# A change to a kernel

A Trainium2 kernel in raw Bass. Each change is traced through the code before it is run; then its result is given, and at the end why.

## The inputs

From the reference program:

~~~python
kernel_name = 'mk_seq_preln_d2_jaxref_r8_4b84d8'
~~~

The reference program's inputs, by name, type and shape:

~~~text
L0_attn_in_features: float32 [16, 256, 128]
L0_attn_Wq: float32 [128, 128]
L0_attn_Wk: float32 [128, 128]
L0_attn_Wv: float32 [128, 128]
L0_attn_Wo: float32 [128, 128]
L0_ffn_router_w: float32 [128, 8]
L0_ffn_router_b: float32 [8]
L0_ffn_w1: float32 [8, 128, 512]
L0_ffn_b1: float32 [8, 512]
L0_ffn_w2: float32 [8, 512, 128]
L0_ffn_b2: float32 [8, 128]
L1_attn_wq: float32 [64, 128]
L1_attn_wk: float32 [64, 128]
L1_attn_wv: float32 [64, 128]
L1_attn_wo: float32 [128, 64]
L1_ffn_w_gate: float32 [128, 8]
L1_ffn_b_gate: float32 [8]
L1_ffn_W1: float32 [8, 128, 512]
L1_ffn_b1: float32 [8, 512]
L1_ffn_W2: float32 [8, 512, 128]
L1_ffn_b2: float32 [8, 128]
~~~

## The kernel

This version passes the check below. Parts that the changes do not touch are left out, as marked.

~~~python
import concourse.bass as bass
from concourse import mybir
from concourse.alu_op_type import AluOpType as ALU
from contextlib import ExitStack
F32 = mybir.dt.float32
BF16 = mybir.dt.bfloat16
I32 = mybir.dt.int32
ACT = mybir.ActivationFunctionType
AX = mybir.AxisListType
P = 128
NSEQ, S, D = 16, 256, 128
TPS = S // P
NT = NSEQ * TPS
H, DH = 16, 8
NQ = H // 4
EPS = 1e-5
NPART = 3
KS = NPART * NPART * DH
KM = KS + NPART
MASKED = -1e30
def counts(value):
    return not isinstance(value, int) or value > 0
def value(eng, v):
    return v if isinstance(v, int) else eng.to_reg(v)
def load_inputs(nc, t, dram):
    with ExitStack() as ctx:
        loaded = ctx.enter_context(nc.semaphore("loaded"))
        iota_base = ctx.enter_context(nc.semaphore("iota_base"))
        zeroed = ctx.enter_context(nc.semaphore("zeroed"))
# ... lines 30 to 32 left out
        def _(sp):
            n = 0
            for half in range(2):
                tiles = slice(half * NT // 2, (half + 1) * NT // 2)
                sp.dma_start(t["x"][:, tiles, :], dram["x"].rearrange("(t p) d -> p t d", p=P)[:, tiles, :]).then_inc(x_loaded[half], 16)
            for name in ("wq0", "wk0", "wv0", "wo0", "wr0", "wr1", "wq1", "wkv1", "wo1", "cst", "tri", "ids"):
                sp.dma_start(t[name][:], dram[name]).then_inc(loaded, 16)
                n += 1
            for name in ("br0", "br1"):
                sp.dma_start(t[name][:], dram[name].to_broadcast([P, E])).then_inc(loaded, 16)
                n += 1
            for name in ("b2r0", "b2r1"):
                sp.dma_start(t[name][:].rearrange("p e d -> p (e d)"), dram[name].to_broadcast([P, E * D])).then_inc(loaded, 16)
                n += 1
            sp.wait_ge(loaded, 16 * n)
            sp.dma_start(t["wpack0"][:], dram["wpack0"]).then_inc(t["packs_loaded"], 16)
        @block.gpsimd
        def _(pool):
# ... lines 51 to 66 stand in the diff
        def _(dve):
            for n, vaug in enumerate(t["vaug"]):
                nc.vector.memset(vaug[:], 0.0).then_inc(zeroed, 1)
                dve.wait_ge(zeroed, n + 1)
                nc.vector.memset(vaug[:, :, :, DH:DH + 1], 1.0)
            nc.vector.memset(t["eps"][:], EPS)
# ... lines 73 to 78 left out
            nc.vector.tensor_copy(t["before"][:], t["tri"][:, 0:P])
            nc.vector.tensor_copy(t["onesb"][:], t["tri"][:, P:2 * P])
def norm_scales(nc, t):
    with ExitStack() as ctx:
# ... lines 83 to 89 left out
        def _(dve):
            nc.vector.tensor_tensor(mean[:], me, mo, ALU.add)
            nc.vector.tensor_tensor(tmp[:, 0, :], me, mo, ALU.subtract)
            nc.vector.tensor_tensor(tmp[:, 1, :], m2e, m2o, ALU.add).then_inc(step, 1)
# ... lines 94 to 98 left out
            nc.vector.scalar_tensor_tensor(out=tmp[:, 3, :], in0=tmp[:, 1, :], scalar=1.0 / D, in1=tmp[:, 2, :],
                                           op0=ALU.mult, op1=ALU.add).then_inc(var_ready, 1)
# ... lines 101 to 103 left out
        def _(act):
            act.wait_ge(var_ready, 1)
            nc.scalar.activation(tmp[:, 4, :], tmp[:, 3, :], ACT.Sqrt, bias=t["eps"][:]).then_inc(std_ready, 1)
# ... lines 107 to 112 stand in the diff
        def sb(name, shape, dt):
            return ctx.enter_context(nc.sbuf_tensor(name, shape, dt))
# ... lines 115 to 121 stand in the diff
        mres = sb("mres", [P, TPS, H], F32)
        mpad = sb("mpad", [P, TPS, P], BF16)
        mparts = mpad[:, :, 0:NPART * H].rearrange("p s (a h) -> p s a h", h=H)
        mT = sb("mT", [NPART * H, S], BF16)
        pT = [sb(f"pT{u}", [P, 3 * 512], F32) for u in range(NQ)]
# ... lines 127 to 132 stand in the diff
        max_ps = ctx.enter_context(nc.psum_tensor("max_ps", [P, 2, 512], F32))
        sc_ps = ctx.enter_context(nc.psum_tensor("sc_ps", [P, 3, 512], F32))
        av_ps = ctx.enter_context(nc.psum_tensor("av_ps", [P, 512], F32))
        mix_ps = ctx.enter_context(nc.psum_tensor("mix_ps", [P, 2, 512], F32))
        xn_ready, xnT_done, xnT_ready = sem("xn_ready"), sem("xnT_done"), sem("xnT_ready")
        qk_done, part1_ready, resid_ready = sem("qk_done"), sem("part1_ready"), sem("resid_ready")
        part2_ready, parts_ready = sem("part2_ready"), sem("parts_ready")
        parts_stored = [sem(f"parts_stored{i}") for i in range(2)]
        stack_loaded = [sem(f"stack_loaded{i}") for i in range(NB)]
        def transfers(c, r, n, k):
            return (c + (n - r)) * (k * 16 // n)
        unit_done, unit_reduced = sem("unit_done"), sem("unit_reduced")
# ... lines 145 to 151 stand in the diff
        def unit_heads(k):
            return (0, 4 * k, 4) if k < 4 else (1, 2 * (k - 4), 2)
        block = ctx.enter_context(nc.Block())
# ... lines 155 to 164 stand in the diff
        @block.tensor
        def _(pe):
            def transpose_x(c, r, reduced):
                pe.wait_ge(xn_ready, c + 1)
                if reduced is not None:
                    pe.wait_ge(unit_reduced, reduced)
                elif c > 0:
                    pe.wait_ge(xnT_ready, c)
                for s in range(TPS):
                    last = nc.tensor.transpose(max_ps[:, 0, s * P:(s + 1) * P], xn[:, s, :], ident[:])
                last.then_inc(xnT_done, 1)
            def project_qk(c, r, reduced):
                pe.wait_ge(xnT_ready, c + 1)
                if reduced is not None:
# ... lines 179 to 186 stand in the diff
                    pe.wait_ge(v_ready, c)
# ... lines 188 to 194 stand in the diff
                if k == 0:
                    pe.wait_ge(stack_loaded[r], transfers(c, r, NB, LD))
                    if counts(c):
                        pe.wait_ge(mT_ready, c)
                if k in (0, 2):
                    pe.wait_ge(xnT_ready, projected)
                if k in (1, 3):
                    pe.wait_ge(resid_ready, projected)
                if counts(c * NU + k - 1):
                    pe.wait_ge(unit_reduced, c * NU + k - 1)
                s, h0, n = unit_heads(k)
                keys = P * (s + 1)
                bank = max_ps[:, k % 2, :].rearrange("p (h k) -> p h k", k=keys)
                nc.tensor.matmul(bank[:, :, keys - P:keys], identb[:], t["mask_qk"][:, 0:n, :],
                                 start=True, stop=False, skip_group_check=True)
                for j in range(n):
                    last = nc.tensor.matmul(bank[:, j, :], qst[r][0:KS, h0 + j, s * P:(s + 1) * P],
                                            kst[r][0:KS, h0 + j, 0:keys], start=False, stop=True, skip_group_check=True)
                last.then_inc(unit_done, 1)
            def transpose_max(c):
                pe.wait_ge(mparts_ready, c + 1)
                out = max_ps[:, 0, :].bitcast(BF16)
                for s in range(TPS):
                    last = nc.tensor.transpose(out[:, s * P:(s + 1) * P], mpad[:, s, :], identb[:])
                last.then_inc(mT_done, 1)
            def scores(c, r, u):
                if u == 0:
                    pe.wait_ge(stack_loaded[r], transfers(c, r, NB, LD))
                    pe.wait_ge(mrows_loaded, (c + 1) * 16)
                if counts(c * NQ + u):
                    pe.wait_ge(probs_ready, c * NQ + u)
# ... lines 226 to 243 stand in the diff
                    u, j = h // 4, h % 4
# ... lines 245 to 251 stand in the diff
                    col = (u % 2) * S
                    rows = slice(32 * j, 32 * j + 32)
                    nc.tensor.matmul(av_ps[rows, col:col + S], vaug[r % 2][:, 0, h, :], pT[u][:, j * S:(j + 1) * S],
                                     start=True, stop=False, tile_position=(0, 32 * j))
                    last = nc.tensor.matmul(av_ps[rows, col + P:col + S], vaug[r % 2][:, 1, h, :],
                                            pT[u][:, 4 * S + j * P:4 * S + (j + 1) * P], start=False, stop=True,
                                            tile_position=(0, 32 * j))
                    if j == 3:
                        last.then_inc(av_done, 1)
            def transpose_o(c, r):
                pe.wait_ge(oT_ready, 2 * (c + 1))
# ... lines 263 to 266 left out
                for s in range(TPS):
                    for u in range(NQ):
                        last = nc.tensor.transpose(mix_ps[:, s, u * P:(u + 1) * P], oT[r % 2][:, u, s * P:(s + 1) * P], ident[:])
                last.then_inc(o_done, 1)
            def t_v(c):
                return c + 2 if not isinstance(c, int) else min(c + 2, NSEQ)
            def transpose_on(c):
                pe.wait_ge(on_ready, c + 1)
                for s in range(TPS):
                    last = nc.tensor.transpose(mix_ps[:, 0, s * P:(s + 1) * P], on[:, s, :], ident[:])
                last.then_inc(onT_done, 1)
            def project_out(c):
                pe.wait_ge(onT_ready, c + 1)
                for s in range(TPS):
                    last = nc.tensor.matmul(mix_ps[:, 0, S + s * P:S + (s + 1) * P], onT[:, s * P:(s + 1) * P],
# ... lines 282 to 301 stand in the diff
                    values(b - 1, before, range(14, 15))
                next_units(0)
                if s4:
# ... lines 305 to 314 stand in the diff
                scores(b, r, 1)
                values(b, r, range(0, 2))
                next_units(3)
                values(b, r, range(2, 4))
                next_units(4)
                scores(b, r, 2)
                next_units(5)
                values(b, r, range(4, 6))
                next_units(6)
                values(b, r, range(6, 8))
                next_units(7)
                scores(b, r, 3)
                if s4:
                    transpose_on(b - 1)
                next_units(8, 9)
                values(b, r, range(8, 10))
                next_units(10, 11)
                values(b, r, range(10, 12))
                if s2:
                    project_v(b + 1, after, b)
                if s4:
                    project_out(b - 1)
# ... lines 337 to 340 left out
                project_out(b)
            run(pe, body, prologue, tail)
        @block.scalar
# ... lines 344 to 354 stand in the diff
                    act.wait_ge(parts_stored[1 - r % 2], transfers(c - 1, 1 - r % 2, 2, WR))
                nc.scalar.copy(parts[:, :, 0, :], max_ps[:, 1, :].rearrange("p (w s) -> p w s", w=2)).then_inc(part1_ready, 1)
            def copy_mT(c, r):
                act.wait_ge(mT_done, c + 1)
                if counts(c * 16):
# ... lines 360 to 367 stand in the diff
                if counts((c - 1) * NQ + u + 1):
                    act.wait_ge(av_done, (c - 1) * NQ + u + 1)
                nc.scalar.activation(pT[u][:], sc_ps[:].rearrange("p a s -> p (a s)"), ACT.Exp,
                                     scale=float(DH) ** -0.5).then_inc(probs_ready, 1)
            def copy_onT(c):
                act.wait_ge(onT_done, c + 1)
                if counts(c):
# ... lines 375 to 390 stand in the diff
                if s4:
                    copy_onT(b - 1)
                if s2:
                    copy_mT(b + 1, (r + 1) % NB)
            def tail(b, r):
                copy_onT(b)
            run(act, body, prologue, tail)
        @block.vector
        def _(dve):
            def normalise(c):
                if counts(c):
                    dve.wait_ge(xnT_done, c)
                for s in range(TPS):
                    i = c * TPS + s
                    last = nc.vector.tensor_scalar(xn[:, s, :], x[:, bass.ds(i, 1), :].rearrange("p a d -> p (a d)"),
                                                   mean[:, bass.ds(i, 1)], rstd[:, bass.ds(i, 1)], ALU.subtract, ALU.mult)
                last.then_inc(xn_ready, 1)
            def residual(c):
                dve.wait_ge(part1_ready, c + 1)
                if counts(c):
                    dve.wait_ge(parts_ready, c)
                nc.vector.tensor_tensor(resid[:], max_ps[:, 1, :].rearrange("p (w s) -> p w s", w=2), parts[:, :, 0, :],
                                        ALU.subtract).then_inc(resid_ready, 1)
                dve.wait_ge(resid_ready, c + 1)
                nc.vector.tensor_copy(parts[:, :, 1, :], resid[:]).then_inc(part2_ready, 1)
            def take_v(c, r):
                dve.wait_ge(v_done, c + 1)
                if counts(NQ * (c - 1)):
                    dve.wait_ge(av_done, NQ * (c - 1))
                nc.vector.tensor_copy(vaug[r % 2][:, :, :, 0:DH].rearrange("p s h d -> p (s h) d"),
                                      mix_ps[:, 1, 0:S].rearrange("p (g d) -> p g d", d=DH)).then_inc(v_ready, 1)
            def reduce_unit(c, k):
                dve.wait_ge(unit_done, c * NU + k + 1)
# ... lines 424 to 429 left out
                nc.vector.reduce_max(mx[:, s, h0:h0 + n], max_ps[:, k % 2, :].rearrange("p (h k) -> p h k", h=n),
                                     axis=AX.X).then_inc(unit_reduced, 1)
            def split_max(c):
                dve.wait_ge(unit_reduced, NU * (c + 1))
# ... lines 434 to 439 left out
                dve.wait_ge(msplit, 3 * c + 2)
                nc.vector.tensor_copy(mparts[:, :, 1, :], mres[:]).then_inc(msplit, 1)
                dve.wait_ge(msplit, 3 * c + 3)
# ... lines 443 to 449 stand in the diff
            def normalise_o(c):
                dve.wait_ge(o_done, c + 1)
                o = mix_ps[:].rearrange("p s (h r) -> p s h r", r=32)
# ... lines 453 to 460 left out
            def add_x(c):
                dve.wait_ge(out_done, c + 1)
                xs = x[:, bass.ds(c * TPS, TPS), :].rearrange("p s d -> p (s d)")
                nc.vector.tensor_tensor(xs, mix_ps[:, 0, S:2 * S], xs, ALU.add).then_inc(x_added, 1)
                dve.wait_ge(x_added, c + 1)
                for s in range(TPS):
                    last = nc.vector.bn_stats(t["stats"][:, bass.ds(c * TPS + s, 1), :], x[:, bass.ds(c * TPS + s, 1), :])
# ... lines 468 to 474 stand in the diff
                for k in range(NU):
                    reduce_unit(0, k)
                split_max(0)
            def body(b, r, s1=True, s2=True, s4=True):
                def next_units(*ks):
                    if s2:
# ... lines 481 to 492 stand in the diff
                take_oT(b, r, 0)
                next_units(7, 8, 9, 10, 11)
                if s2:
                    split_max(b + 1)
                    take_v(b + 1, (r + 1) % NB)
                if s4:
                    add_x(b - 1)
# ... lines 500 to 503 left out
            run(dve, body, prologue, tail)
        @block.gpsimd
        def _(pool):
            def other_parts(c):
# ... lines 508 to 519 stand in the diff
            def store_parts(c, r):
                p = r % 2
                ready, readers = value(sp, c + 1), value(sp, transfers(c - 2, (r - 2) % NB, NB, LD))
                sp.wait_ge(parts_ready, ready)
                if counts(readers):
                    sp.wait_ge(stack_loaded[(r - 2) % NB], readers)
                sp.dma_start(scratch[p].rearrange("w a d h s -> (d h) (w a) s"), parts[:].rearrange("p w a s -> p (w a) s")
                             ).then_inc(parts_stored[p], 16)
            def load_stack(c, r):
                p = r % 2
                stored, read = value(sp, transfers(c, p, 2, WR)), value(sp, NQ * (c - 3))
                sp.wait_ge(parts_stored[p], stored)
                if counts(read):
                    sp.wait_ge(scores_done, read)
                for i in range(NPART):
                    rows = slice(NPART * i * DH, NPART * (i + 1) * DH)
                    sp.dma_start(kst[r][rows, :, :], scratch[p][1].rearrange("a d h s -> (a d) (h s)")).then_inc(stack_loaded[r], 16)
                for i in range(NPART):
                    for a in range(NPART):
                        rows = slice((NPART * i + a) * DH, (NPART * i + a + 1) * DH)
                        sp.dma_start(qst[r][rows, :, :], scratch[p][0, i].rearrange("d h s -> d (h s)")).then_inc(stack_loaded[r], 16)
            cleared = t["queue"].rearrange("(c p r) d -> c p (r d)", c=NSEQ, p=P)
            def clear_queue(c):
                sp.dma_start(cleared[bass.ds(c, 1), :, :].rearrange("a p f -> p (a f)"), t["nothing"][:]).then_inc(t["queue_cleared"], 16)
            def prologue():
                for c in range(2):
                    store_parts(c, c)
                    load_stack(c, c)
            def body(b, r, s1=True, s2=True, s4=True):
                if s1:
                    store_parts(b + 2, (r + 2) % NB)
                    load_stack(b + 2, (r + 2) % NB)
                clear_queue(b)
            run(sp, body, prologue, lambda b, r: None)
E, FF = 8, 512
FC = FF // P
RT = 2 * P
PK = 2 * FF + FC
NOWHERE = 1 << 20
# ... lines 559 to 563 left out
def route(nc, t, slots, w):
# ... lines 565 to 572 left out
    with ExitStack() as ctx:
        def sb(name, shape, dt):
            return ctx.enter_context(nc.sbuf_tensor(f"{name}_{w}", shape, dt))
        def ps(name, shape):
            return ctx.enter_context(nc.psum_tensor(f"{name}_{w}", shape, F32))
        def sem(name):
            return ctx.enter_context(nc.semaphore(name))
# ... lines 580 to 596 left out
        scattered = sem("scattered")
        xr_ready, both_ready, xT_done, xT_ready = sem("xr_ready"), sem("both_ready"), sem("xT_done"), sem("xT_ready")
        lg_done, lg_read, picked, ranked, rank_read = sem("lg_done"), sem("lg_read"), sem("picked"), sem("ranked"), sem("rank_read")
        seated, gate_in, gate_exp, step = sem("seated"), sem("gate_in"), sem("gate_exp"), sem("step")
# ... lines 601 to 604 left out
        def _(dve):
# ... lines 606 to 610 left out
            def normalise(g):
                par = g
                nc.vector.tensor_copy(xr[par][:, :, :, D:D + 1].bitcast(I32).rearrange("p t k a -> p t (k a)"),
                                      t["ids"][:, g * GT:(g + 1) * GT, 0:slots])
                for k in range(GT):
                    i = g * GT + k
                    nc.vector.tensor_scalar(xr[par][:, k, 0, 0:D], x[:, i, :], mean[:, i:i + 1], rstd[:, i:i + 1],
                                            ALU.subtract, ALU.mult).then_inc(xr_ready, 1)
# ... lines 619 to 639 left out
            def seat(g):
# ... lines 641 to 644 left out
                nc.vector.tensor_tensor(filled[:], rank_ps[:, J, :], filled[:], ALU.add).then_inc(rank_read, 1)
# ... lines 646 to 649 left out
            dve.wait_ge(t["queue_cleared"], 16 * NSEQ)
# ... lines 651 to 696 left out
        def _(act):
            for g in range(NG):
                for h in range(2):
# ... lines 700 to 703 left out
                    nc.scalar.copy(xrT[h][:], xT_ps[h][:]).then_inc(xT_ready, 1)
                if slots == 2:
                    act.wait_ge(xr_ready, GT * (g + 1))
                    nc.scalar.copy(xr[g][:, :, 1, 0:D], xr[g][:, :, 0, 0:D]).then_inc(both_ready, 1)
# ... lines 708 to 713 left out
        def _(pe):
# ... lines 715 to 731 left out
            def rank(g):
# ... lines 733 to 736 left out
                nc.tensor.matmul(rank_ps[:].rearrange("p j e -> p (j e)"), t["before"][:], pick[:].rearrange("p j e -> p (j e)"),
                                 start=True, stop=False, skip_group_check=True)
                for j in range(J):
                    last = nc.tensor.matmul(rank_ps[:, j + 1:J + 1, :], t["onesb"][:],
                                            pick[:, j:j + 1, :].to_broadcast([P, J - j, E]), start=False, stop=(j == J - 1),
                                            skip_group_check=True)
# ... lines 743 to 749 left out
        def _(pool):
            pool.wait_ge(t["queue_cleared"], 16 * NSEQ)
# ... lines 752 to 762 left out
def experts(nc, t, slots, w, ys):
    NTL, pads, tidx, queue = n_tiles(slots), t["pads"], t["tidx"], t["queue"]
    ident, wpack = t["ident"], t[f"wpack{w}"]
    with ExitStack() as ctx:
        def sb(name, shape, n=2, dt=F32):
            return [ctx.enter_context(nc.sbuf_tensor(f"{name}{i}_{w}", shape, dt)) for i in range(n)]
        def ps(name, shape):
            return ctx.enter_context(nc.psum_tensor(f"{name}_{w}", shape, F32))
        def sem(name):
            return ctx.enter_context(nc.semaphore(name))
# ... lines 773 to 779 left out
        xt_loaded = [sem(f"xt_loaded{i}") for i in range(4)]
        y_stored = [sem(f"y_stored{i}") for i in range(2)]
        xT_done, xT_ready, w1_ready, w2_ready = sem("xT_done"), sem("xT_ready"), sem("w1_ready"), sem("w2_ready")
        go_ready = sem("go_ready")
        h_done, hT_ready, y_done, y_ready = sem("h_done"), sem("hT_ready"), sem("y_done"), sem("y_ready")
# ... lines 785 to 798 left out
        def _(pool):
# ... lines 800 to 809 left out
            def body(i, r):
                if has(i - 2):
                    scatter(i - 2, r % 2, (r + 2) % 4)
# ... lines 813 to 816 left out
        def _(sp):
            def load(i, r):
                row = sp.value_load(tidx[0:1, 1, bass.ds(i, 1)], min_val=0, max_val=E * CAP - RT)
                free = value(sp, i - 3)
                if counts(free):
                    sp.wait_ge(xT_done, free)
                    sp.wait_ge(go_ready, free)
# ... lines 824 to 827 left out
            def body(i, r):
                if has(i + 3):
                    load(i + 3, (r + 3) % 4)
            run(sp, body)
        @block.vector
        def _(dve):
# ... lines 834 to 858 left out
            def take_y(i, par):
# ... lines 860 to 864 left out
                nc.vector.tensor_tensor(yt[par][:], y_ps[par][:, 0:RT].rearrange("p (s d) -> p s d", d=D), bias,
                                        ALU.add).then_inc(y_ready, 1)
# ... lines 867 to 869 left out
            def body(i, r):
                par = r % 2
                if has(i + 1):
                    copy_w1(i + 1, 1 - par)
                    take_xT(i + 1, 1 - par)
                if has(i - 1):
                    take_go(i - 1, (r - 1) % 4)
                if has(i - 2):
                    take_y(i - 2, par)
                if has(i):
                    copy_w2(i, par)
            run(dve, body)
        @block.scalar
        def _(act):
# ... lines 884 to 891 left out
            def body(i, r):
                par = r % 2
                if has(i):
                    relu(i, par)
            run(act, body)
        @block.tensor
        def _(pe):
# ... lines 899 to 925 left out
            def body(i, r):
                par = r % 2
                first = isinstance(i, int) and i == 0
                if first:
                    hidden(i, par)
                if has(i + 1):
                    transpose_in(i + 1, (r + 1) % 4)
                if has(i) and not first:
                    hidden(i, par)
                if has(i - 1):
                    second(i - 1, 1 - par)
            run(pe, body)
def combine(nc, t, slots, w, ys, out=None):
# ... lines 939 to 944 left out
    with ExitStack() as ctx:
# ... lines 946 to 951 left out
        def _(sp):
            for c in range(NCH):
                for k in range(slots):
                    sp.dma_start(back[:, k, c * CT:(c + 1) * CT, :], ys_v[k, c]).then_inc(loaded[c], 16)
            if out is not None:
                for c in range(NCH):
                    sp.wait_ge(added[slots - 1], (c + 1) * CT)
                    sp.dma_start(out_v[c], x[:, c * CT:(c + 1) * CT, :]).then_inc(stored, 16)
                sp.wait_ge(stored, 16 * NCH)
        if slots == 2:
# ... lines 962 to 968 left out
            def _(pool):
                for j in range(NT):
                    pool.wait_ge(weighed, j + 1)
                    nc.gpsimd.tensor_tensor(x[:, j, :], back[:, 0, j, :], x[:, j, :], ALU.add).then_inc(added[0], 1)
        @block.vector
        def _(dve):
            for i in range(NT + 1):
                if i < NT:
# ... lines 977 to 980 left out
                    nc.vector.scalar_tensor_tensor(out=x[:, i, :], in0=back[:, slots - 1, i, :], scalar=gates[:, slots - 1, i:i + 1],
                                                   in1=x[:, i, :], op0=ALU.mult, op1=ALU.add).then_inc(added[slots - 1], 1)
# ... lines 983 to 985 left out
DL = 64
def linear_attention(nc, t, dram):
    x, mean, rstd, ident = t["x"], t["mean"], t["rstd"], t["ident"]
    LAST = 4
    with ExitStack() as ctx:
        def sb(name, shape):
            return [ctx.enter_context(nc.sbuf_tensor(f"{name}{i}", shape, F32)) for i in range(2)]
        def ps(name, shape):
            return ctx.enter_context(nc.psum_tensor(name, shape, F32))
        def sem(name):
            return ctx.enter_context(nc.semaphore(name))
        xn, xnT, kv = sb("lxn", [P, TPS, D]), sb("lxnT", [D, S]), sb("lkv", [P, TPS, 2 * DL])
# ... lines 998 to 1002 left out
        zeroed, xn_ready, x_done, xnT_ready = sem("zeroed"), sem("xn_ready"), sem("x_done"), sem("xnT_ready")
        qkv_done, qkv_ready, e_done, e_ready = sem("qkv_done"), sem("qkv_ready"), sem("e_done"), sem("e_ready")
        f_done, f_ready, o_done, x_added, stats_done = sem("f_done"), sem("f_ready"), sem("o_done"), sem("x_added"), sem("stats_done")
# ... lines 1006 to 1017 left out
        def _(sp):
            sp.dma_start(t["wpack1"][:], dram["wpack1"]).then_inc(t["packs_loaded"], 16)
        @block.vector
        def _(dve):
            def normalise(i, r):
                if counts(i - 1):
                    dve.wait_ge(x_done, i - 1)
                for s in range(TPS):
                    k = i * TPS + s
                    last = nc.vector.tensor_scalar(xn[r % 2][:, s, :], x[:, bass.ds(k, 1), :].rearrange("p a d -> p (a d)"),
                                                   mean[:, bass.ds(k, 1)], rstd[:, bass.ds(k, 1)], ALU.subtract, ALU.mult)
                last.then_inc(xn_ready, 1)
            def add_x(i, r):
                dve.wait_ge(o_done, i + 1)
                xs = x[:, bass.ds(i * TPS, TPS), :].rearrange("p s d -> p (s d)")
                nc.vector.tensor_tensor(xs, o_ps[r % 2][:, 0:S], xs, ALU.add).then_inc(x_added, 1)
# ... lines 1034 to 1040 left out
            def body(i, r):
                if has(i + 1) and not (isinstance(i, int) and i + 1 >= NSEQ):
                    normalise_next(i, r)
                if has(i - 4):
                    add_x(i - 4, r)
# ... lines 1046 to 1049 left out
        def _(act):
            act.wait_ge(zeroed, 2)
            def body(i, r):
                if has(i - 3):
                    if counts(i - 2):
                        act.wait_ge(f_done, i - 2)
                    if counts(i - 4):
                        act.wait_ge(o_done, i - 4)
                    nc.scalar.mul(f[(r + 1) % 2][:], f_ps[0:DL, 0:D], (3.0 / DL) ** 0.5).then_inc(f_ready, 1)
                if has(i - 2):
                    if counts(i - 1):
                        act.wait_ge(e_done, i - 1)
                    if counts(i - 4):
                        act.wait_ge(f_done, i - 4)
                    nc.scalar.copy(eT[r % 2][:, 0:DL], e_ps[0:DL, 0:DL]).then_inc(e_ready, 1)
                if has(i - 1):
                    p = (r + 1) % 2
                    if counts(i):
                        act.wait_ge(qkv_done, i)
                    if counts(i - 3):
                        act.wait_ge(e_done, i - 3)
                    if counts(i - 4):
                        act.wait_ge(o_done, i - 4)
                    nc.scalar.copy(qT[(r + 3) % 4][:], qkv_ps[p][0:DL, 0:S])
                    nc.scalar.copy(kv[p][:].rearrange("p s d -> p (s d)"), qkv_ps[p][:, S:2 * S]).then_inc(qkv_ready, 1)
                if has(i):
                    act.wait_ge(x_done, i + 1)
                    if counts(i - 1):
                        act.wait_ge(qkv_done, i - 1)
                    nc.scalar.copy(xnT[r % 2][:], x_ps[:, 0:S]).then_inc(xnT_ready, 1)
            run(act, body)
        @block.tensor
        def _(pe):
            def body(i, r):
# ... lines 1084 to 1093 left out
                if has(i - 3):
# ... lines 1095 to 1098 left out
                    nc.tensor.matmul(f_ps[:, 0:D], eT[q][:], t["wo1"][:], start=True, stop=True).then_inc(f_done, 1)
# ... lines 1100 to 1108 left out
                if has(i - 1):
                    if counts(i):
                        pe.wait_ge(xnT_ready, i)
# ... lines 1112 to 1118 left out
                if has(i):
                    pe.wait_ge(xn_ready, i + 1)
                    if counts(i):
                        pe.wait_ge(xnT_ready, i)
# ... lines 1123 to 1125 left out
            run(pe, body)
def program(nc, dram):
    ys = nc.dram_tensor("expert_rows", (2 * NT * P, D), F32).ap()
    scratch = [nc.dram_tensor(f"parts_scratch{i}", (2, NPART, DH, H, S), BF16).ap() for i in range(2)]
    with ExitStack() as ctx:
        t = {"queue": nc.dram_tensor("expert_queues", (E * CAP, D + 1), F32).ap(), "packs_loaded": ctx.enter_context(nc.semaphore("packs_loaded")),
             "queue_cleared": ctx.enter_context(nc.semaphore("queue_cleared"))}
# ... lines 1133 to 1135 left out
        alloc(ctx, ("x", [P, NT, D], F32), ("stats", [P, NT, 6], F32), ("mean", [P, NT], F32), ("rstd", [P, NT], F32),
              ("ntmp", [P, 5, NT], F32), ("eps", [P, 1], F32), ("ident", [P, P], F32), ("identb", [P, P], BF16),
              ("wr0", [D, E], F32), ("br0", [P, E], F32), ("wr1", [D, E], F32), ("br1", [P, E], F32), ("b2r0", [P, E, D], F32), ("b2r1", [P, E, D], F32),
              ("cst", [P, NCST], F32), ("ids", [P, NT, 2], I32), ("tri", [P, 2 * P], F32), ("before", [P, P], BF16), ("onesb", [P, P], BF16),
              ("wq1", [D, DL], F32), ("wkv1", [D, 2 * DL], F32), ("wo1", [DL, D], F32),
              ("gates", [P, 2, NT], F32), ("pads", [P, 2 * n_tiles(2)], I32), ("tidx", [P, 2, n_tiles(2)], I32),
# ... lines 1142 to 1148 stand in the diff
            t["vaug"] = [c1.enter_context(nc.sbuf_tensor(f"vaug{i}", [P, TPS, H, 32], F32)) for i in range(2)]
            load_inputs(nc, t, dram)
            norm_scales(nc, t)
# ... lines 1152 to 1163 left out
def kernel(**inputs):
# ... lines 1165 to 1169 left out
    def by_feature(w):
        return lay(w.reshape(H, DH, D).transpose(2, 1, 0).reshape(D, D))
# ... lines 1172 to 1202 left out
~~~

## The check

Each version is built for the chip and then run in the instruction-level simulator with its race detector on. The run must end, and the outputs must be finite and agree with the reference within bounds. A version can fail by a data race, a semaphore race, a deadlock, NaN or inf, wrong values, a read of memory that it has not written, or a refusal by the build. The simulator fills memory that was never written with NaN and refuses most reads of bytes that still belong to an earlier tile.

## Change 1, to the kernel above

~~~diff
--- before.py
+++ after.py
@@ -51,16 +51,13 @@
             nc.gpsimd.memset(t["ident"][:], 0.0).then_inc(iota_base, 1)
             nc.gpsimd.memset(t["identb"][:], 0.0).then_inc(iota_base, 1)
             nc.gpsimd.memset(t["mask_qk"][:], 0.0).then_inc(iota_base, 1)
-            nc.gpsimd.memset(t["mask_kq"][:], 0.0).then_inc(iota_base, 1)
-            pool.wait_ge(iota_base, 4)
+            pool.wait_ge(iota_base, 3)
             for name in ("ident", "identb"):
                 nc.gpsimd.affine_select(out=t[name][:], in_=t[name][:], compare_op=ALU.not_equal, fill=1.0,
                                         base=0, pattern=[[-1, P]], channel_multiplier=1).then_inc(iota_base, 1)
             nc.gpsimd.affine_select(out=t["mask_qk"][:], in_=t["mask_qk"][:], compare_op=ALU.is_ge, fill=MASKED,
                                     base=0, pattern=[[0, 4], [-1, P]], channel_multiplier=1).then_inc(iota_base, 1)
-            nc.gpsimd.affine_select(out=t["mask_kq"][:], in_=t["mask_kq"][:], compare_op=ALU.is_ge, fill=MASKED,
-                                    base=0, pattern=[[0, 4], [1, P]], channel_multiplier=-1).then_inc(iota_base, 1)
-            pool.wait_ge(iota_base, 8)
+            pool.wait_ge(iota_base, 6)
             for kst in t["kst"]:
                 nc.gpsimd.memset(kst[64:96, :, :], 1.0)
         @block.vector
@@ -107,6 +104,7 @@
 def causal_attention(nc, t, scratch):
     NU = 12
     NB = 4
+    LEAD = 3
     WR, LD = 1, NPART + NPART * NPART
     x, mean, rstd = t["x"], t["mean"], t["rstd"]
     with ExitStack() as ctx:
@@ -115,7 +113,7 @@
         def sem(name):
             return ctx.enter_context(nc.semaphore(name))
         xn = sb("xn", [P, TPS, D], F32)
-        xnT = [sb(f"xnT{i}", [D, S], F32) for i in range(2)]
+        xnT = [sb(f"xnT{i}", [D, S], F32) for i in range(NB)]
         parts = sb("parts", [P, 2, NPART, S], BF16)
         resid = sb("resid", [P, 2, S], F32)
         mx = sb("mx", [P, TPS, H], F32)
@@ -127,6 +125,7 @@
         oT = [sb(f"oT{i}", [P, NQ, S], F32) for i in range(2)]
         rcp = sb("rcp", [P, TPS, H], F32)
         on = sb("on", [P, TPS, D], F32)
+        turn = sb("turn", [P, NQ], F32)
         onT = sb("onT", [D, S], F32)
         qst, kst, vaug = t["qst"], t["kst"], t["vaug"]
         ident, identb = t["ident"], t["identb"]
@@ -145,7 +144,7 @@
         msplit, mparts_ready = sem("msplit"), sem("mparts_ready")
         mT_done, mT_ready, mrows_loaded = sem("mT_done"), sem("mT_ready"), sem("mrows_loaded")
         v_done, v_ready = sem("v_done"), sem("v_ready")
-        scores_done, probs_ready, av_done, oT_ready = sem("scores_done"), sem("probs_ready"), sem("av_done"), sem("oT_ready")
+        scores_done, probs_ready, probs_causal, av_done, oT_ready = sem("scores_done"), sem("probs_ready"), sem("probs_causal"), sem("av_done"), sem("oT_ready")
         o_done, rcp_ready, on_ready = sem("o_done"), sem("rcp_ready"), sem("on_ready")
         onT_done, onT_ready, out_done, x_added = sem("onT_done"), sem("onT_ready"), sem("out_done"), sem("x_added")
         stats_done = sem("stats_done")
@@ -155,10 +154,10 @@
         def run(eng, body, prologue, tail):
             prologue()
             body(0, 0, s4=False)
-            body(1, 1)
             with eng.Fori(0, (NSEQ - 4) // NB) as i:
-                for k in range(2, 2 + NB):
+                for k in range(1, 1 + NB):
                     body(i * NB + k, k % NB)
+            body(NSEQ - 3, (NSEQ - 3) % NB, s1=False)
             body(NSEQ - 2, (NSEQ - 2) % NB, s1=False)
             body(NSEQ - 1, (NSEQ - 1) % NB, s1=False, s2=False)
             tail(NSEQ - 1, (NSEQ - 1) % NB)
@@ -179,8 +178,8 @@
                     pe.wait_ge(unit_reduced, reduced)
                 elif c > 0:
                     pe.wait_ge(resid_ready, c)
-                nc.tensor.matmul(max_ps[:, 1, 0:S], t["wq0"][:], xnT[r % 2][:], start=True, stop=True)
-                nc.tensor.matmul(max_ps[:, 1, S:2 * S], t["wk0"][:], xnT[r % 2][:], start=True, stop=True).then_inc(qk_done, 1)
+                nc.tensor.matmul(max_ps[:, 1, 0:S], t["wq0"][:], xnT[r][:], start=True, stop=True)
+                nc.tensor.matmul(max_ps[:, 1, S:2 * S], t["wk0"][:], xnT[r][:], start=True, stop=True).then_inc(qk_done, 1)
             def project_v(c, r, normed):
                 pe.wait_ge(xnT_ready, c + 1)
                 if counts(c):
@@ -188,7 +187,7 @@
                 if counts(normed):
                     pe.wait_ge(on_ready, normed)
                 for s in range(TPS):
-                    last = nc.tensor.matmul(mix_ps[:, 1, s * P:(s + 1) * P], xnT[r % 2][:, s * P:(s + 1) * P],
+                    last = nc.tensor.matmul(mix_ps[:, 1, s * P:(s + 1) * P], xnT[r][:, s * P:(s + 1) * P],
                                             t["wv0"][:], start=True, stop=True)
                 last.then_inc(v_done, 1)
             def unit(c, r, k, projected):
@@ -226,18 +225,14 @@
                 for bk in range(3):
                     keys = slice(0, P) if bk < 2 else slice(P, S)
                     if bk < 2:
-                        diag = sc_ps[:, bk, :].rearrange("p (h q) -> p h q", q=S)[:, :, 0:P]
-                        nc.tensor.matmul(diag, identb[:], t["mask_kq"][:, 0:2, :], start=True, stop=False, skip_group_check=True)
                         for n in range(2):
                             h = 4 * u + 2 * bk + n
                             last = nc.tensor.matmul(sc_ps[:, bk, n * S:(n + 1) * S], kst[r][0:KM, h, keys],
-                                                    qst[r][0:KM, h, :], start=False, stop=True, skip_group_check=True)
+                                                    qst[r][0:KM, h, :], start=True, stop=True)
                     else:
-                        nc.tensor.matmul(sc_ps[:, 2, :].rearrange("p (h q) -> p h q", q=P), identb[:], t["mask_kq"][:],
-                                         start=True, stop=False, skip_group_check=True)
                         for n in range(4):
                             last = nc.tensor.matmul(sc_ps[:, 2, n * P:(n + 1) * P], kst[r][0:KM, 4 * u + n, keys],
-                                                    qst[r][0:KM, 4 * u + n, P:S], start=False, stop=True, skip_group_check=True)
+                                                    qst[r][0:KM, 4 * u + n, P:S], start=True, stop=True)
                 last.then_inc(scores_done, 1)
             def values(c, r, heads):
                 for h in heads:
@@ -245,7 +240,7 @@
                     if j == 0:
                         if u == 0:
                             pe.wait_ge(v_ready, c + 1)
-                        pe.wait_ge(probs_ready, c * NQ + u + 1)
+                        pe.wait_ge(probs_causal, c * NQ + u + 1)
                         if u % 2 == 0:
                             if counts(c * 2 + u // 2):
                                 pe.wait_ge(oT_ready, c * 2 + u // 2)
@@ -282,20 +277,21 @@
                                             t["wo0"][:], start=True, stop=True)
                 last.then_inc(out_done, 1)
             def prologue():
-                for c in range(2):
+                for c in range(LEAD):
                     transpose_x(c, c, None)
                     project_qk(c, c, None)
                 project_v(0, 0, 0)
                 for k in range(NU):
-                    unit(0, 0, k, 2)
+                    unit(0, 0, k, LEAD)
                 transpose_max(0)
             def body(b, r, s1=True, s2=True, s4=True):
-                before, after, later = (r - 1) % NB, (r + 1) % NB, (r + 2) % NB
-                seen = b + 3 if s1 else NSEQ
+                before, after, later = (r - 1) % NB, (r + 1) % NB, (r + LEAD) % NB
+                earlier = b + LEAD if not isinstance(b, int) else min(b + LEAD, NSEQ)
+                seen = b + LEAD + 1 if s1 else NSEQ
                 def next_units(*ks):
                     if s2:
                         for k in ks:
-                            unit(b + 1, after, k, b + 2 if k < 2 else seen)
+                            unit(b + 1, after, k, earlier if k < 2 else seen)
                 if s4:
                     values(b - 1, before, range(12, 14))
                     transpose_max(b)
@@ -305,10 +301,10 @@
                     values(b - 1, before, range(15, 16))
                 next_units(1)
                 if s1:
-                    transpose_x(b + 2, later, NU * (b + 1) + 1)
+                    transpose_x(b + LEAD, later, NU * (b + 1) + 1)
                 scores(b, r, 0)
                 if s1:
-                    project_qk(b + 2, later, NU * (b + 1) + 2)
+                    project_qk(b + LEAD, later, NU * (b + 1) + 2)
                 if s4:
                     transpose_o(b - 1, before)
                 next_units(2)
@@ -344,11 +340,11 @@
         def _(act):
             def copy_xT(c, r):
                 act.wait_ge(xnT_done, c + 1)
-                if counts(c - 1):
-                    act.wait_ge(v_done, c - 1)
-                if counts(c - 1):
-                    act.wait_ge(qk_done, c - 1)
-                nc.scalar.copy(xnT[r % 2][:], max_ps[:, 0, 0:S]).then_inc(xnT_ready, 1)
+                if counts(c - NB + 1):
+                    act.wait_ge(v_done, c - NB + 1)
+                if counts(c - NB + 1):
+                    act.wait_ge(qk_done, c - NB + 1)
+                nc.scalar.copy(xnT[r][:], max_ps[:, 0, 0:S]).then_inc(xnT_ready, 1)
             def first_part(c, r):
                 act.wait_ge(qk_done, c + 1)
                 if counts(c):
@@ -360,8 +356,6 @@
                     act.wait_ge(mrows_loaded, c * 16)
                 nc.scalar.copy(mT[:], max_ps[:, 0, :].bitcast(BF16)[0:NPART * H, 0:S]).then_inc(mT_ready, 1)
                 act.wait_ge(mT_ready, c + 1)
-                if counts(NQ * (c - 3)):
-                    act.wait_ge(scores_done, NQ * (c - 3))
                 act.dma_start(qst[r][KS:KM, :, :], mT[:]).then_inc(mrows_loaded, 16)
             def exp(c, u):
                 act.wait_ge(scores_done, c * NQ + u + 1)
@@ -375,16 +369,16 @@
                     act.wait_ge(out_done, c)
                 nc.scalar.copy(onT[:], mix_ps[:, 0, 0:S]).then_inc(onT_ready, 1)
             def prologue():
-                for c in range(2):
+                for c in range(LEAD):
                     copy_xT(c, c)
                     first_part(c, c)
                 copy_mT(0, 0)
             def body(b, r, s1=True, s2=True, s4=True):
                 if s1:
-                    copy_xT(b + 2, (r + 2) % NB)
+                    copy_xT(b + LEAD, (r + LEAD) % NB)
                 exp(b, 0)
                 if s1:
-                    first_part(b + 2, (r + 2) % NB)
+                    first_part(b + LEAD, (r + LEAD) % NB)
                 exp(b, 1)
                 exp(b, 2)
                 exp(b, 3)
@@ -443,7 +437,7 @@
                 nc.vector.tensor_tensor(mparts[:, :, 2, :], mres[:], mparts[:, :, 1, :], ALU.subtract).then_inc(mparts_ready, 1)
             def take_oT(c, r, pair):
                 dve.wait_ge(av_done, NQ * c + 2 * pair + 2)
-                if counts(c - 1):
+                if pair == 0 and counts(c - 1):
                     dve.wait_ge(o_done, c - 1)
                 nc.vector.tensor_copy(oT[r % 2][:, 2 * pair:2 * pair + 2, :].rearrange("p u s -> p (u s)"),
                                       av_ps[:]).then_inc(oT_ready, 1)
@@ -468,7 +462,7 @@
                 last.then_inc(stats_done, 1)
             def prologue():
                 nc.vector.memset(mpad[:], 0.0)
-                for c in range(2):
+                for c in range(LEAD):
                     normalise(c)
                     residual(c)
                 take_v(0, 0)
@@ -481,12 +475,12 @@
                         for k in ks:
                             reduce_unit(b + 1, k)
                 if s1:
-                    normalise(b + 2)
+                    normalise(b + LEAD)
                 next_units(0, 1)
                 if s4:
                     take_oT(b - 1, (r - 1) % NB, 1)
                 if s1:
-                    residual(b + 2)
+                    residual(b + LEAD)
                 if s4:
                     normalise_o(b - 1)
                 next_units(2, 3, 4, 5, 6)
@@ -508,12 +502,24 @@
                 pool.wait_ge(part2_ready, c + 1)
                 nc.gpsimd.tensor_tensor(parts[:, :, 2, :], resid[:], parts[:, :, 1, :],
                                         ALU.subtract).then_inc(parts_ready, 1)
+            def drop_future(c, u):
+                pool.wait_ge(probs_ready, c * NQ + u + 1)
+                nc.gpsimd.tensor_tensor(turn[:, u:u + 1], t["eps"][:], t["eps"][:], ALU.add)
+                square = pT[u][:, 0:4 * S].rearrange("p (h q) -> p h q", q=S)[:, :, 0:P]
+                nc.gpsimd.affine_select(out=square, in_=square, compare_op=ALU.is_ge, fill=0.0, base=0,
+                                        pattern=[[0, 4], [1, P]], channel_multiplier=-1)
+                square = pT[u][:, 4 * S:4 * S + 4 * P].rearrange("p (h q) -> p h q", q=P)
+                nc.gpsimd.affine_select(out=square, in_=square, compare_op=ALU.is_ge, fill=0.0, base=0,
+                                        pattern=[[0, 4], [1, P]], channel_multiplier=-1).then_inc(probs_causal, 1)
             def prologue():
-                other_parts(0)
-                other_parts(1)
+                for c in range(LEAD):
+                    other_parts(c)
             def body(b, r, s1=True, s2=True, s4=True):
+                drop_future(b, 0)
                 if s1:
-                    other_parts(b + 2)
+                    other_parts(b + LEAD)
+                for u in range(1, NQ):
+                    drop_future(b, u)
             run(pool, body, prologue, lambda b, r: None)
         @block.sync
         def _(sp):
@@ -1142,7 +1148,7 @@
               ("wpack0", [P, E, PK], F32))
         with ExitStack() as c1:
             alloc(c1, ("wq0", [D, D], F32), ("wk0", [D, D], F32), ("wv0", [D, D], F32), ("wo0", [D, D], F32),
-                  ("mask_qk", [P, 4, P], BF16), ("mask_kq", [P, 4, P], BF16))
+                  ("mask_qk", [P, 4, P], BF16))
             t["qst"] = [c1.enter_context(nc.sbuf_tensor(f"qst{i}", [P, H, S], BF16)) for i in range(4)]
             t["kst"] = [c1.enter_context(nc.sbuf_tensor(f"kst{i}", [P, H, S], BF16)) for i in range(4)]
             alloc(c1, ("nothing", [P, E * CAP // NSEQ // P * (D + 1)], F32))
~~~

### Trace

1. Hunks in order.
   - `load_inputs`: the `mask_kq` memset and select are removed; the `iota_base` waits become 3 and 6.
   - `causal_attention`: `LEAD = 3`; `xnT` has 4 buffers; `turn` [P, 4] F32 and semaphore `probs_causal` are new.
   - `run`: the Fori trips use k = 1..4, and `body(NSEQ - 3, ..., s1=False)` is peeled.
   - PE: `xnT[r]`; scores have no mask matmul and use `start=True`; values wait on `probs_causal`; the lead is 3; `earlier` is new.
   - ACT: `copy_xT` waits use c - 3; `copy_mT` loses its `scores_done` wait; the lead is 3.
   - DVE: the `take_oT` wait is only for pair 0; the lead is 3.
   - Pool: `drop_future` edits `pT`; the lead is 3.
   - `program`: `mask_kq` is no longer allocated. The SP block has no hunk.

2. Do the `iota_base` counts agree? Three memsets give 3. Two selects in the name loop and one for `mask_qk` give 6. The waits are 3 and 6. The printed uses of `mask_kq` are all removed. This closes.

3. Which chunks does `run` now give each engine? NSEQ = 16, NB = 4, so Fori has 3 trips. `body(0)` comes first. Trip 0 gives b = 1..4, trip 1 gives 5..8 and trip 2 gives 9..12. Then come 13, 14 and 15, all with `s1=False`. For `k % NB`, b = 4 gives r = 0 and b = 12 gives r = 0, so the slots match. Producers that use LEAD cover 0, 1, 2 in the prologue and b + 3 = 3..15 in the bodies. That is all 16 chunks.

4. Is a new `xnT` slot overwritten too soon? Chunk 4 writes slot 0 and waits for `v_done` 1 and `qk_done` 1, both of which include chunk 0. Chunk 15 waits for 12, which covers chunk 11 in slot 3. Both readers of each slot are covered.

5. Are `max_ps` banks 0 and 1 handed over properly with three chunks in the prologue? `transpose_x(c)` waits `xnT_ready` c and `project_qk(c)` waits `resid_ready` c. Unit 0 of chunk 0 waits `xnT_ready` 3 and unit 1 waits `resid_ready` 3. In body b, k = 0 and 1 use `earlier` = b + 3, the number before this body's transpose. From k = 2, `seen` = b + 4 includes it. For b = 13, both are 16, which the producers reach by step 3. The bank handover closes.

6. Does removing the `scores_done` wait in `copy_mT` free `qst[r][KS:KM]` too early? ACT runs `exp(b, 3)`, which waits `scores_done` b * 4 + 4, before `copy_mT(b + 1)`. The removed count was 4 * (b - 2), which is smaller. ACT issues the DMA after that wait, so old chunk b - 3 is finished.

7. Is `drop_future` ordered and legal? It waits `probs_ready`, so `pT[u]` has been written. Pool touches only SBUF. The two regions are columns 0..1023 (four heads, query half 0..127 of each 256) and 1024..1535 (four heads by 128). The pattern keeps q - key >= 0, the causal half, and fills 0 elsewhere. The last select increments `probs_causal`.

   Is the first select complete when the increment arrives? Both selects work elementwise in place, and a core serves its own partitions of each instruction in turn, as the Trainium skill's GPSIMD page states. The completion of the second instruction needs every core to have come past the first. PE waits `c * NQ + u + 1`. The next `exp` on `pT[u]` waits `av_done`, which follows those PE reads. `turn` is written by Pool alone, from `eps`, which DVE wrote in the earlier phase.

8. Does the narrowed `take_oT` wait expose `oT`? For c, pair 0 waits `o_done` c - 1 and pair 1 runs later on the same DVE queue, so the wait already holds. With b = 1 in the Fori loop, pair 1 of chunk 0 would have needed -1; it is now skipped.

9. Do SP's stores keep pace with a lead of 3? The printed SP code, with no hunk, is:
   - prologue: `for c in range(2): store_parts(c, c); load_stack(c, c)`
   - body: `if s1: store_parts(b + 2, (r + 2) % NB)` and `load_stack(b + 2, (r + 2) % NB)`

   First trips: the prologue stores chunks 0 and 1. ACT's `first_part(2)` waits only for chunk 1's store, so the ACT prologue proceeds. SP `body(0)` then stores chunk 2 once `parts_ready` is 3, and Pool's prologue supplies that count. ACT's `first_part(3)` in its body 0 waits for chunk 2's store. It passes.

   Middle trip b = 6: SP stores and loads chunk 8. ACT `first_part(9)` waits for chunk 8's store. PE needs chunk 7's stack in that body, already issued at b = 5. The order is consistent.

   Last trips: before the change, b = 0..13 ran with `s1=True`, so b + 2 reached 15. Now the last body with `s1=True` is b = 12, so SP stores and loads 14. Bodies 13, 14 and 15 only call `clear_queue`. Does anything else load chunk 15? No printed line increments `stack_loaded` outside `load_stack`, and its callers are the two above.

10. What does PE require for chunk 15? In body b = 14 with `s2=True`, `next_units(0)` calls `unit(15, 3, 0, ...)`, whose first line is `pe.wait_ge(stack_loaded[r], transfers(c, r, NB, LD))`. LD = 3 + 9 = 12, so the count is (15 + (4 - 3)) * (12 * 16 // 4) = 16 * 48 = 768. Each `load_stack` adds 12 * 16 = 192. Slot 3 gets chunks 3, 7 and 11, which gives 576. Check the rule on chunk 11: (11 + 1) * 48 = 576, which is exactly met. So 768 is never reached.

11. Could another engine rescue this? SP finishes its bodies without any wait for chunk 15. ACT, DVE and Pool have produced chunk 15's parts in body 12, but nobody stores them. PE stops in body 14. DVE then waits `unit_done` for chunk 15's units, ACT waits for later `scores_done`, and the block never ends.

12. Is an earlier certain failure visible? The SBUF change is two more `xnT` buffers (2048 bytes), 16 bytes of `turn` and minus 1024 bytes of `mask_kq`, about 1 KiB net. The full total cannot be formed from the printed lines. The unmasked exponentials could be larger than before, but they are replaced before PE reads them. The waits in the left-out lines of `normalise_o` and `transpose_o` with chunk 0 in the loop cannot be checked.

13. Weighing: the handovers of `xnT`, `qst`, `pT` and the PSUM banks close. The lost SP transfer for chunk 15 holds on every schedule. The forecast is that the run stops with PE waiting for `stack_loaded[3]` at 768 while it stands at 576, a deadlock.

Verdict before the run: it deadlocks (chance of passing: 3 in 100).

### Result

The version deadlocked.

~~~text
DeadlockException: Deadlock detected!
simulate(): machine quiescent with 17 timeline(s) still parked — deadlock:
  core 0 I-1468: parked on SemWait { wait: SyncWait { sync_type: semaphore, id: 123, ant_name: Some("stack_loaded3"), wait_mode: sem_ge_imm, wait_value: Some(768), wait_reg: None }, receive_overhead_ns: 12 }
  core 0 I-1999: parked on SemWait { wait: SyncWait { sync_type: semaphore, id: 133, ant_name: Some("scores_done"), wait_mode: sem_ge_imm, wait_value: Some(57), wait_reg: None }, receive_overhead_ns: 4 }
  core 0 I-2859: parked on SemWait { wait: SyncWait { sync_type: semaphore, id: 124, ant_name: Some("unit_done"), wait_mode: sem_ge_imm, wait_value: Some(181), wait_reg: None }, receive_overhead_ns: 11 }
  core 0 I-3120: parked on SemWait { wait: SyncWait { sync_type: semaphore, id: 134, ant_name: Some("probs_ready"), wait_mode: sem_ge_imm, wait_value: Some(57), wait_reg: None }, receive_overhead_ns: 35 }
[cut]
~~~

## Trying a fix

Steps 9 and 10 found this fault: the parked wait on `stack_loaded3` for 768 is PE's for chunk 15, while slot 3 stops at 576. The SP producer must cover chunks 0 to 15 at `LEAD`, in its prologue and its bodies.

~~~diff
--- before.py
+++ after.py
@@ -549,11 +549,11 @@
                 sp.dma_start(cleared[bass.ds(c, 1), :, :].rearrange("a p f -> p (a f)"), t["nothing"][:]).then_inc(t["queue_cleared"], 16)
             def prologue():
-                for c in range(2):
+                for c in range(LEAD):
                     store_parts(c, c)
                     load_stack(c, c)
             def body(b, r, s1=True, s2=True, s4=True):
                 if s1:
-                    store_parts(b + 2, (r + 2) % NB)
-                    load_stack(b + 2, (r + 2) % NB)
+                    store_parts(b + LEAD, (r + LEAD) % NB)
+                    load_stack(b + LEAD, (r + LEAD) % NB)
                 clear_queue(b)
             run(sp, body, prologue, lambda b, r: None)
~~~

The prologue handles chunks 0 to 2 and bodies 0 to 12 handle 3 to 15, so slot 3 reaches 768. Loading b + 3 waits for `scores_done` 4 * b, which PE reaches before body b and which frees the slot of chunk b - 1. Scratch reuse keeps its counts. The remaining risk is a fault hidden by the deadlock, in left-out waits or in the new Pool selects; it looks modest. Chance of passing: 88 in 100.

The patched version passed the check.

The run confirms that every wait is met in the simulator with SP at `LEAD`; the patched version was not run on a chip. The patch cures the fault and keeps the lead of 3. It adds no line that waits; the third pass of SP's prologue only runs waits that the code already had. The left-out waits raised as a risk in the forecast caused no failure, but neither they nor the change's other hunks were tested alone.

## Why change 1 failed

The rule comes from the code: a `wait_ge` for more than the sum of all increments that the program makes to that semaphore can never be met. Before the change, `body(1, 1)` and the loop kept `s1=True` through body 13, so SP's `b + 2` still reached the last chunk. A chip would hang too (not run).

The trace in hindsight. Steps 9 and 10 decided it and hold: SP's last chunk is one short of what PE's wait needs. The message confirms the semaphore and the awaited count; the standing value is arithmetic from the code. Step 11's parked engines are borne out, Pool being parked as well. Step 12 left the lines of `normalise_o` and `transpose_o` open; the patched version passes without touching them, so no fault there showed in the simulator. The closures in steps 4 to 8 agree with that pass, which settles nothing about the chip.

To carry over. When a software pipeline's lead and its peeled bodies change, list for every engine the chunks it handles under the new schedule, including an engine whose code has no hunk. Compare the last wait on each semaphore with the sum of its increments.
